# A change to a kernel

A Trainium2 kernel in raw Bass. Each change is traced through the code before it is run; then its result is given, and at the end why.

## The inputs

From the reference program:

~~~python
kernel_name = 'mk_xattn_ffn_d4_seqx_r4_92bfa8'
~~~

The reference program's inputs, by name, type and shape:

~~~text
x: float32 [16, 128, 256]
ctx_1024: float32 [16, 128, 256]
mask_1x1xSxS2_bk0: bool [1, 1, 128, 128]
L0_xattn_Wq: float32 [256, 256]
L0_xattn_bq: float32 [256]
L0_xattn_Wk: float32 [256, 256]
L0_xattn_bk: float32 [256]
L0_xattn_Wv: float32 [256, 256]
L0_xattn_bv: float32 [256]
L0_xattn_Wo: float32 [256, 256]
L0_xattn_bo: float32 [256]
L0_ffn_clip_x: float32 [1]
L0_ffn_clip_down: float32 [1]
L0_ffn_w_gate: float32 [704, 256]
L0_ffn_w_up: float32 [704, 256]
L0_ffn_w_down: float32 [256, 704]
L1_xattn_Wq: float32 [256, 256]
L1_xattn_bq: float32 [256]
L1_xattn_Wk: float32 [256, 256]
L1_xattn_bk: float32 [256]
L1_xattn_Wv: float32 [256, 256]
L1_xattn_bv: float32 [256]
L1_xattn_Wo: float32 [256, 256]
L1_xattn_bo: float32 [256]
L1_ffn_w1: float32 [1024, 256]
L1_ffn_b1: float32 [1024]
L1_ffn_w2: float32 [256, 1024]
L1_ffn_b2: float32 [256]
L2_xattn_Wq: float32 [256, 256]
L2_xattn_bq: float32 [256]
L2_xattn_Wk: float32 [256, 256]
L2_xattn_bk: float32 [256]
L2_xattn_Wv: float32 [256, 256]
L2_xattn_bv: float32 [256]
L2_xattn_Wo: float32 [256, 256]
L2_xattn_bo: float32 [256]
L2_ffn_wi: float32 [1024, 256]
L2_ffn_bi: float32 [1024]
L2_ffn_wo: float32 [256, 1024]
L2_ffn_bo: float32 [256]
L2_ffn_lora_A: float32 [8, 16, 256]
L2_ffn_lora_B: float32 [8, 1024, 16]
L2_ffn_gate_w: float32 [8, 256]
L2_ffn_gate_b: float32 [8]
L3_xattn_q_w: float32 [256, 256]
L3_xattn_k_w: float32 [256, 256]
L3_xattn_norm_w: float32 [256]
L3_xattn_gate_w: float32 [256, 256]
L3_xattn_gate_b: float32 [256]
L3_ffn_Wq: float32 [4, 256, 256]
L3_ffn_bq: float32 [4, 256]
L3_ffn_Wk: float32 [4, 256, 256]
L3_ffn_bk: float32 [4, 256]
L3_ffn_Wv: float32 [4, 256, 256]
L3_ffn_bv: float32 [4, 256]
L3_ffn_Wg1: float32 [256, 128]
L3_ffn_bg1: float32 [128]
L3_ffn_Wg2: float32 [128, 4]
L3_ffn_bg2: float32 [4]
L3_ffn_Wo: float32 [256, 256]
L3_ffn_bo: float32 [256]
~~~

## The kernel

This version passes the check below. Parts that the changes do not touch are left out, as marked.

~~~python
from contextlib import ExitStack
import concourse.bass as bass
from concourse import mybir
F32 = mybir.dt.float32
BF16 = mybir.dt.bfloat16
U8 = mybir.dt.uint8
I32 = mybir.dt.int32
ALU = mybir.AluOpType
ACT = mybir.ActivationFunctionType
AX = mybir.AxisListType
P = 128
NB = 16
D = 256
DC = D // P
# ... lines 15 to 17 left out
NQ = 4
HQ = NH // NQ
NS = 2
TURNS = NB // NS
BANK = 512
# ... lines 23 to 29 left out
class Section:
# ... lines 31 to 34 left out
    def sb(self, name, shape, dt=F32):
        return self.ctx.enter_context(self.nc.sbuf_tensor(f"{self.name}_{name}", shape, dt))
    def ps(self, name, shape, dt=F32):
        return self.ctx.enter_context(self.nc.psum_tensor(f"{self.name}_{name}", shape, dt))
    def sem(self, name):
        s = self.nc.alloc_semaphore(f"{self.name}_{name}")
        self.sems.append(s)
        return s
    def per_stream(self, name):
        return [self.sem(f"{name}{s}") for s in range(NS)]
# ... lines 45 to 52 left out
def arrived(eng, g, *groups):
    for what in groups:
        eng.wait_ge(g.loaded[what], 16 * g.counts[what])
# ... lines 56 to 59 left out
class Turned:
    def __init__(self, sec, banks, jobs):
        self.banks, self.ps, self.sb = banks, sec.sem("turned_ps"), sec.sem("turned_sb")
        self.lots = [jobs[n:n + 4] for n in range(0, len(jobs), 4)]
    def tensor(self, pe, ident):
        for n, lot in enumerate(self.lots):
# ... lines 66 to 70 left out
            mm.then_inc(self.ps, 1)
    def scalar(self, act):
        for n, lot in enumerate(self.lots):
            act.wait_ge(self.ps, n + 1)
# ... lines 75 to 78 left out
    def wait(self, eng):
        eng.wait_ge(self.sb, len(self.lots))
class LayerNorm:
    def __init__(self, sec, g):
# ... lines 83 to 87 left out
        self.s_aggr, self.s_std, self.s_step = sec.sem("ln_aggr"), sec.sem("ln_std"), sec.sem("ln_step")
        self.s_xn = sec.per_stream("xn")
    def vector_start(self, dve):
        for b in range(NB):
            ins = dve.bn_aggr(self.mv[:, b, :], self.g.stats[:, b, :])
# ... lines 93 to 97 left out
        dve.scalar_tensor_tensor(out=self.t1[:, :], in0=var, scalar=LN_EPS, in1=self.r0[:, :], op0=ALU.add,
# ... lines 99 to 103 left out
        dve.scalar_tensor_tensor(out=self.rstd[:, :, 0], in0=self.t2[:, :], scalar=1.5, in1=self.r0[:, :],
                                 op0=ALU.add, op1=ALU.mult).then_inc(self.s_step, 1)
        dve.wait_ge(self.s_step, 4)
    def scalar_start(self, act):
        act.wait_ge(self.s_aggr, 1)
        act.activation(self.std[:, :], self.mv[:, :, 1], ACT.Sqrt, bias=self.g.eps[:, 0:1]).then_inc(self.s_std, 1)
# ... lines 110 to 114 left out
    def vector_stats(self, dve, s, i, s_x):
        dve.wait_ge(s_x[s], i)
        apart(dve, self.g)
        dve.bn_stats(self.g.stats[:, NS * (i - 1) + s, :], tile_of(self.g, i, s))
class Rsqrt:
    STEPS = 12
    def __init__(self, sec, name, width):
# ... lines 122 to 124 left out
        self.s = sec.sem(f"{name}_step")
    def vector(self, dve, src, scale, eps, i):
# ... lines 127 to 131 left out
        link(1, dve.tensor_scalar(v, src, scale, eps, ALU.mult, ALU.add))
        link(2, dve.tensor_scalar(j, v.bitcast(I32), 1, None, ALU.arith_shift_right))
        link(3, dve.tensor_scalar(y.bitcast(I32), j, -1.0, float(0x5F3759DF), ALU.mult, ALU.add))
        for k in (4, 7, 10):
            link(k, dve.tensor_tensor(t, v, y, ALU.mult))
            link(k + 1, dve.scalar_tensor_tensor(out=u, in0=t, scalar=-0.5, in1=y, op0=ALU.mult, op1=ALU.mult))
            link(k + 2, dve.scalar_tensor_tensor(out=y, in0=u, scalar=1.5, in1=y, op0=ALU.add, op1=ALU.mult))
        return y
def tile_of(g, i, s):
    return g.x[:, NS * (i - 1) + s, :]
class Pair:
    def __init__(self, first, v):
        self.first, self.v = first, v
        self.pair = bass.ds(first, NS)
# ... lines 146 to 155 stand in the diff
    pass
def setup(nc, g, a):
    sec = Section(nc, "setup")
    with sec:
        ctx_nat = sec.sb("ctx_nat", [P, NB, D])
        banks = banks_of(sec)
        s_const, s_zero = sec.sem("const"), sec.sem("zero")
        s_ps, s_sb = sec.sem("ctx_ps"), sec.sem("ctx_sb")
        s_ctx = sec.sem("ctx_in")
        flat = [banks[s][n] for n in range(4) for s in range(NS)]
        with sec.block() as block:
# ... lines 167 to 191 left out
            def _(dve):
                dve.memset(g.eps[:, :], LN_EPS).then_inc(s_const, 1)
                dve.memset(g.onesP[:, :], 1.0).then_inc(s_const, 1)
                dve.memset(g.magic[:, :], MAGIC).then_inc(s_const, 1)
                dve.wait_ge(g.loaded["x"], 16)
                for b in range(NB):
                    dve.bn_stats(g.stats[:, b, :], g.x[:, b, :])
# ... lines 199 to 203 left out
                dve.tensor_scalar(g.hidden[:, :], g.mask, 0.0, HIDDEN, ALU.is_equal, ALU.mult)
                for n in range(1, NB, 2):
                    dve.wait_ge(s_ps, n + 1)
                    dve.tensor_copy(g.ctxT[:, n, :, :], flat[n % 8][:, 0:D]
                                    .rearrange("p (c t) -> p c t", c=DC)).then_inc(s_sb, 1)
            @block.scalar
            def _(act):
                for n in range(0, NB, 2):
                    act.wait_ge(s_ps, n + 1)
                    act.copy(g.ctxT[:, n, :, :], flat[n % 8][:, 0:D]
                             .rearrange("p (c t) -> p c t", c=DC)).then_inc(s_sb, 1)
            @block.tensor
            def _(pe):
                pe.wait_ge(s_const, 6)
                for n in range(NB):
# ... lines 219 to 222 left out
                    for c in range(DC):
                        mm = pe.transpose(flat[n % 8][:, c * P:c * P + P], ctx_nat[:, n, c * P:c * P + P],
# ... lines 225 to 228 left out
        self.b, self.s, self.v, self.nth, self.earlier = b, s, v, nth, earlier
# ... lines 230 to 237 left out
class LoopStep:
    def __init__(self, eng, i, odd, known):
        self.eng, self.i, self.odd, self.known = eng, i, odd, known
    def snap(self, factor, plus):
        if (factor, plus) == (1, 0):
            return self.i
        if (factor, plus) not in self.known:
            self.known[factor, plus] = self.eng.snap(factor * self.i + plus)
        return self.known[factor, plus]
    def at(self, k):
        n = self.odd + k
        half = n // 2
        return Seq(2 * self.i + n, n % 2, self.snap(1, half + 1), lambda t: self.snap(NQ, NQ * half + 1 + t),
                   lambda m: self.at(k - m))
def sweep(eng, step, ahead=2, behind=2):
# ... lines 253 to 261 left out
def attention(nc, g, name, kind, w, turned, needs):
    sec = Section(nc, name)
    LAG = 2 if kind == PRUNED else 1
    with sec:
        ln = LayerNorm(sec, g)
        S = [sec.ps(f"scores{n}", [P, BANK]) for n in range(2)]
        T = [sec.ps(f"probsT{n}", [P, BANK]) for n in range(2)]
        F = [sec.ps(f"projected{n}", [P, BANK]) for n in range(2)]
# ... lines 270 to 274 left out
        sbs = lambda nm, shape, dt=F32: [sec.sb(f"{nm}{s}", shape, dt) for s in range(2)]
# ... lines 276 to 287 left out
        s_one = sec.sem("ones_set")
# ... lines 289 to 318 left out
        with sec.block() as block:
            @block.sync
            def _(sp):
                def step(st):
                    new, cur = st.at(2), st.at(0)
                    if new:
                        if cur:
                            sp.wait_ge(s_v_ps[cur.s], cur.v)
                        sp.dma_start(ctxT[new.s][:, :, :], g.ctxT[:, new.b, :, :]).then_inc(s_ctx[new.s], 16)
# ... lines 328 to 330 left out
            def _(pool):
# ... lines 332 to 336 left out
                def step(st):
                    nxt, new = st.at(1), st.at(2)
                    if nxt:
                        s = nxt.s
                        pool.wait_ge(s_k[s], nxt.v)
                        for c in range(DC):
                            pool.tensor_tensor(
                                kbd[s][:, c, :, :], kT[s][:, c, :].unsqueeze(1).to_broadcast([P, HC, P]),
                                g.hmask[:, :].unsqueeze(2).to_broadcast([P, HC, P]), ALU.mult).then_inc(s_kbd[s], 1)
                    if new and kind == MIXED:
                        for n in range(2):
                            pool.wait_ge(s_more[n][new.s], new.v)
                        for n, lot in enumerate(lots):
                            pool.tensor_tensor(mix[new.s][:, lot], mix[new.s][:, lot], mix1[:, lot], ALU.add
                                               ).then_inc(s_mixed[n][new.s], 1)
                    if nxt:
                        pool.wait_ge(ln.s_xn[s], nxt.v)
                        pool.tensor_tensor(g.x[:, nxt.b, :], g.x[:, nxt.b, :], w["bo"], ALU.add
                                           ).then_inc(s_bo[s], 1)
                sweep(pool, step)
            @block.tensor
            def _(pe):
# ... lines 359 to 363 left out
                def turn_x(q):
                    pe.wait_ge(ln.s_xn[q.s], q.v)
                    before = q.earlier(1)
                    if before:
                        pe.wait_ge(s_q[before.s], before.v)
# ... lines 369 to 377 left out
                def project_k(q):
                    before = q.earlier(1)
                    if before:
                        pe.wait_ge(s_v[before.s], before.v)
# ... lines 382 to 386 left out
                    project(F[1], weights(q.s)["Wk"], kv[q.s]).then_inc(s_k_ps[q.s], 1)
                def project_q(q):
# ... lines 389 to 391 left out
                    project(F[0], weights(q.s)["Wq"], xT[q.s]).then_inc(s_q_ps[q.s], 1)
# ... lines 393 to 413 left out
                def turn_probs(q, t):
                    before = q.earlier(1)
                    pe.wait_ge(s_ex[q.s], q.nth(t))
                    if kind == PRUNED:
                        pe.wait_ge(s_rls[q.s], q.nth(t))
                        if t == 0 and before:
                            pe.wait_ge(s_cs[before.s], before.v)
# ... lines 421 to 429 left out
                def values(q, t):
                    before = q.earlier(1)
                    pe.wait_ge(s_pt[q.s], q.nth(t))
                    if t == 0:
# ... lines 434 to 437 left out
                        if before:
                            done = s_x if kind == PRUNED else s_on
                            pe.wait_ge(done[before.s], before.v)
# ... lines 441 to 445 left out
                def turn_out(q):
                    pe.wait_ge(s_on[q.s], q.v)
                    before = q.earlier(1)
                    if before:
                        pe.wait_ge(s_x[before.s], before.v)
# ... lines 451 to 455 left out
                def project_out(q):
# ... lines 457 to 460 left out
                    mm.then_inc(s_y[q.s], 1)
                def step(st):
                    cur, prev, nxt, new, last = st.at(0), st.at(-1), st.at(1), st.at(2), st.at(-LAG)
                    for t in range(NQ):
                        if cur:
                            scores(cur, t)
                        if kind == PRUNED:
                            if last and t < 2:
                                values(last, 2 * t)
                                values(last, 2 * t + 1)
                        elif t < 2:
                            if prev:
                                values(prev, t + 2)
                        elif cur:
                            values(cur, t - 2)
                        if t == 0 and nxt:
                            project_k(nxt)
                        if t == 1:
                            if nxt:
                                project_q(nxt)
                            if kind == PRUNED and prev:
                                pe.wait_ge(s_cs[prev.s], prev.v)
                                pe.transpose(CT, cs[prev.s][:, :], g.ident[:, :]).then_inc(s_csT[prev.s], 1)
                        if t == 2:
                            if last:
                                turn_out(last)
                            if nxt:
                                project_v(nxt)
                        if t == 3:
                            if new:
                                turn_x(new)
                            if last:
                                project_out(last)
                            if kind == PRUNED and prev:
                                pe.wait_ge(s_keep[prev.s], prev.v)
                                pe.matmul(KT, cst2[prev.s][:, :], g.ident[0:NH, 0:NH], start=True,
                                          stop=True).then_inc(s_kT[prev.s], 1)
                        if t == 0 and prev:
                            turn_probs(prev, NQ - 1)
                        if t > 0 and cur:
                            turn_probs(cur, t - 1)
                sweep(pe, step)
            @block.scalar
            def _(act):
# ... lines 505 to 511 left out
                def step(st):
                    cur, prev, nxt, new, last = st.at(0), st.at(-1), st.at(1), st.at(2), st.at(-LAG)
                    for t in range(NQ):
                        if t == 2 and last:
                            act.wait_ge(s_oT_ps[last.s], last.v)
                            act.copy(oT[last.s][:, :, :], two(Y)).then_inc(s_oT[last.s], 1)
                        if t == 3 and new:
                            act.wait_ge(s_xT_ps[new.s], new.v)
                            act.copy(xT[new.s][:, :, :], two(F[0])).then_inc(s_xT[new.s], 1)
                        if cur:
                            act.wait_ge(s_sh[cur.s], cur.nth(t))
                            if kind == PRUNED:
                                for h in range(HQ):
                                    n = t * HQ + h
                                    ex = act.activation(pr[:, t, h, :], pr[:, t, h, :], ACT.Exp, scale=DH ** -0.5,
                                                        accum_out=ls[cur.s][:, n:n + 1])
                            else:
                                ex = act.activation(pr[:, t, :, :], pr[:, t, :, :], ACT.Exp, scale=DH ** -0.5)
                            ex.then_inc(s_ex[cur.s], 1)
                        if t == 0 and prev:
                            copy_probs(prev, NQ - 1)
                        if t > 0 and cur:
                            copy_probs(cur, t - 1)
                        if kind == MIXED and new and t < 2:
                            if t == 0 and cur:
                                act.wait_ge(s_v[cur.s], cur.v)
                            if t == 1 and nxt:
                                act.wait_ge(s_mixed[1][nxt.s], nxt.v)
                            act.activation((mix[new.s], mix1)[t][:, :], g.experts[:, t, :], ACT.Copy,
                                           scale=g.gates[:, new.b, t, :]).then_inc(s_share[t][new.s], 1)
                sweep(act, step)
            @block.vector
            def _(dve):
# ... lines 545 to 547 left out
                def soft(q, t, last_group):
                    s, before = q.s, q.earlier(1)
# ... lines 550 to 555 left out
                    if before:
                        dve.wait_ge(s_tp[before.s], before.nth(t))
# ... lines 558 to 578 left out
                def drop_keys(q):
# ... lines 580 to 590 left out
                    dve.tensor_scalar(m8[s][:, 1, NDROP - 8:8], m8[s][:, 1, NDROP - 8:8], 0.0, -BIG,
                                      ALU.mult, ALU.add).then_inc(s_fill[s], 1)
# ... lines 593 to 605 left out
                def step(st):
                    cur, prev, nxt, new, last = st.at(0), st.at(-1), st.at(1), st.at(2), st.at(-LAG)
                    for t in range(NQ):
# ... lines 609 to 621 left out
                        before = (cur, t - 1) if t > 0 else (prev, NQ - 1)
# ... lines 623 to 628 left out
                        if kind == MIXED and new and 1 <= t <= 2:
                            to = (mix[new.s], mix1)[t - 1][:, :]
                            dve.wait_ge(s_share[t - 1][new.s], new.v)
                            dve.scalar_tensor_tensor(
                                out=to, in0=g.experts[:, t + 1, :], scalar=g.gates[:, new.b, t + 1, :], in1=to,
                                op0=ALU.mult, op1=ALU.add).then_inc(s_more[t - 1][new.s], 1)
# ... lines 635 to 651 left out
                    if last:
                        s = last.s
                        dve.wait_ge(s_y[s], last.v)
                        dve.wait_ge(s_bo[s], last.v)
                        dve.tensor_tensor(g.x[:, last.b, :], Y[:, D:2 * D], g.x[:, last.b, :], ALU.add
                                          ).then_inc(s_x[s], 1)
                        dve.wait_ge(s_x[s], last.v)
# ... lines 659 to 666 left out
def rounded(eng, out, tmp, src, scalar, sem, n, clip=None):
    lo, hi = clip or (-128.0, 127.0)
    eng.tensor_scalar(tmp, src, scalar, MAGIC, ALU.mult, ALU.add).then_inc(sem, 1)
    eng.wait_ge(sem, n + 1)
    eng.tensor_scalar(tmp, tmp, MAGIC + hi, MAGIC + lo, ALU.min, ALU.max).then_inc(sem, 1)
    eng.wait_ge(sem, n + 2)
    eng.tensor_scalar(out, tmp, MAGIC, None, ALU.subtract).then_inc(sem, 1)
    eng.wait_ge(sem, n + 3)
class GlobalMax:
    def __init__(self, sec, name, bank):
        self.ps, self.one = bank, sec.sb(f"{name}_one", [1, 1])
        self.s_row, self.s_one, self.s_all = sec.sem(f"{name}_row"), sec.sem(f"{name}_one"), sec.sem(f"{name}_all")
    def tensor(self, pe, g, col, s_col, n):
        pe.wait_ge(s_col, n)
        pe.transpose(self.ps[0:1, 0:P], col, g.ident[:, :]).then_inc(self.s_row, 1)
# ... lines 682 to 684 left out
    def vector(self, dve):
        dve.wait_ge(self.s_row, 1)
        dve.tensor_reduce(self.one[:, :], self.ps[0:1, 0:P], AX.X, ALU.max).then_inc(self.s_one, 1)
        dve.wait_ge(self.s_all, 1)
        return self.ps[:, P:P + 1]
def fake_quant_ffn(nc, g, w):
    sec = Section(nc, "L0f")
    with sec:
# ... lines 693 to 697 left out
        xqT = sec.sb("xqT", [P, DC, NB * P], BF16)
# ... lines 699 to 702 left out
        s_sc, s_w, s_w2, s_amax, s_col, s_q, s_xq = (sec.sem(n) for n in (
            "scales", "w_steps", "w_rounded", "tile_amax", "amax_col", "q_steps", "xq_ready"))
        s_dr, s_t_ps, s_t_sb, s_row_ps = sec.sem("x_steps"), sec.sem("turned_ps"), sec.sem("turned_sb"), sec.sem("row_ps")
        half_col = sec.sb("amax_cols", [P, 2])
        s_idb = sec.sem("identb")
        with ExitStack() as early:
# ... lines 709 to 717 left out
            with sec.block() as block:
# ... lines 719 to 745 left out
                def _(act):
# ... lines 747 to 749 left out
                    act.activation(act_scale[:, 0:1], w["clip_x"], ACT.Exp, scale=-1.0).then_inc(s_sc, 1)
                    act.activation(act_scale[:, 1:2], w["clip_down"], ACT.Exp, scale=-1.0).then_inc(s_sc, 1)
# ... lines 752 to 764 left out
                def _(dve):
# ... lines 766 to 780 left out
                    for src, out, q in (("gate", sg, wq["gate"]), ("up", su, wq["up"]), ("down", sd, wdq)):
# ... lines 782 to 789 left out
                        dve.tensor_scalar(tmp, tmp, MAGIC, None, ALU.add).then_inc(s_w, 1)
# ... lines 791 to 803 left out
                    dve.tensor_scalar(act_scale[:, 2:4], act_scale[:, 0:2], 1.0, QMAX, ALU.add, ALU.mult).then_inc(s_sc, 1)
# ... lines 805 to 821 left out
        ga = sec.sb("silu_gate", [P, 3, BANK])
        s_gu_ps, s_silu, s_h, s_free, s_mx = (sec.sem(n) for n in ("gate_up_ps", "silu", "h", "banks_free", "h_amax"))
        with sec.block() as block:
            @block.tensor
            def _(pe):
                with pe.Fori(1, NG + 1) as i:
                    for f in range(FC0):
                        k = f % 3
                        pe.wait_ge(s_free, FC0 * i - FC0 + f + 1)
                        for m, n in enumerate(("gate", "up")):
                            for c in range(DC):
                                mm = pe.matmul(banks[2 * k + m][:, :], wT[n][:, c, f * P:f * P + P],
                                               xqT[:, c, bass.ts(i - 1, BANK)], start=(c == 0), stop=(c == DC - 1))
# ... lines 835 to 837 left out
            def _(act):
                with act.Fori(1, NG + 1) as i:
                    for f in range(FC0):
                        act.wait_ge(s_free, FC0 * i - FC0 + f + 1)
                        act.wait_ge(s_gu_ps, FC0 * i - FC0 + f + 1)
                        act.activation(ga[:, f % 3, :], banks[2 * (f % 3)][:, :], ACT.Silu,
                                       scale=sg[:, f:f + 1]).then_inc(s_silu, 1)
            @block.vector
            def _(dve):
                dve.memset(g.pad[0:1, 0:1], 0.0).then_inc(s_free, 3)
                with dve.Fori(1, NG + 1) as i:
                    for f in range(FC0):
                        dve.wait_ge(s_silu, FC0 * i - FC0 + f + 1)
                        dve.scalar_tensor_tensor(out=h[:, f, bass.ts(i - 1, BANK)], in0=banks[2 * (f % 3) + 1][:, :],
# ... lines 852 to 865 left out
        s_hr, s_hc, s_hq, s_y, s_yt, s_x = (sec.sem(n) for n in ("h_scaled", "h_clipped", "hq", "y", "y_scaled", "x_done"))
        with sec.block() as block:
            @block.scalar
            def _(act):
                with act.Fori(1, NB + 1) as i:
                    hb = h[:, :, bass.ts(i - 1, P)]
                    act.activation(hb, hb, ACT.Identity, bias=g.magic[:, 0:1], scale=act_scale[:, 7:8]).then_inc(s_hr, 1)
            @block.vector
            def _(dve):
                with dve.Fori(1, NB // 2 + 1) as i:
# ... lines 876 to 882 left out
                    for s in range(2):
                        b = 2 * i - 2 + s
                        dve.wait_ge(s_y, 2 * i - 1 + s)
                        dve.tensor_tensor(yt[:, s, :], banks[s][:, 0:D], sd_row[:, :], ALU.mult).then_inc(s_yt, 1)
                        dve.wait_ge(s_yt, 2 * i - 1 + s)
                        dve.tensor_tensor(g.x[:, b, :], yt[:, s, :], g.x[:, b, :], ALU.add).then_inc(s_x, 1)
                    dve.wait_ge(s_x, 2 * i)
                    apart(dve, g)
                    for s in range(2):
                        dve.bn_stats(g.stats[:, 2 * i - 2 + s, :], g.x[:, 2 * i - 2 + s, :])
            @block.tensor
            def _(pe):
                with pe.Fori(1, NB // 2 + 1) as i:
                    for s in range(2):
                        pe.wait_ge(s_hq, 2 * i - 1 + s)
                        for f in range(FC0):
                            mm = pe.matmul(banks[s][:, 0:D], hq[:, s, f, :], wdT[:, f, :], start=(f == 0),
                                           stop=(f == FC0 - 1))
                        mm.then_inc(s_y, 1)
def bitlinear_ffn(nc, g, w):
    sec = Section(nc, "L1f")
    F = 1024
# ... lines 905 to 917 stand in the diff
        wsum, wmean, winv = sec.sb("wsum", [P, 2]), sec.sb("wmean", [P, 2]), sec.sb("winv", [P, 2])
        s_f1, s_f2, s_f3, s_fac, s_deq = ([sec.sem(f"{n}{k}") for k in range(2)] for n in (
            "amax_normed", "scale", "inverse", "factor", "dequant"))
        s_am, s_scaled, s_qT_ps, s_qT = ([sec.per_stream(f"{n}{k}_") for k in range(2)] for n in (
            "amax", "scaled", "qT_ps", "qT"))
        s_h_ps, s_h = ([[sec.sem(f"{n}{s}_{m}") for m in range(2)] for s in range(NS)] for n in ("h_ps", "h_pre"))
        s_sq, s_gelu, s_y, s_bo, s_x = (sec.per_stream(n) for n in ("squares", "gelu", "y", "b2_added", "x_done"))
        s_ms, s_nm = sec.sem("mean_square"), sec.sem("minus_magic")
        s_ws, s_wps, s_wst, s_wq = sec.sem("w_sums"), sec.sem("w_mean_ps"), sec.sem("w_steps"), sec.sem("w_rounded")
# ... lines 927 to 933 stand in the diff
            with sec.block() as block:
# ... lines 935 to 941 stand in the diff
                            pe.wait_ge(s_t_sb, k - 5)
                        for m in range(4):
                            mm = pe.transpose(flat[k % 6][:, :].bitcast(BF16)[:, m * P:m * P + P],
                                              blocks[4 * k + m][0], g.identb[:, :])
                        mm.then_inc(s_t_ps, 1)
                @block.scalar
                def _(act):
                    for k in range(len(blocks) // 4):
                        act.wait_ge(s_t_ps, k + 1)
                        for m in range(4):
                            cp = act.copy(blocks[4 * k + m][1], flat[k % 6][:, :].bitcast(BF16)[:, m * P:m * P + P])
                        cp.then_inc(s_t_sb, 1)
                @block.vector
                def _(dve):
                    arrived(dve, g, "L1_ffn")
                    for n in range(2):
# ... lines 958 to 964 stand in the diff
                    dve.wait_ge(s_wst, 2)
                    for n in range(2):
                        src = w[f"w{n + 1}"]
                        rounded(dve, wq[n][:, :, :], src, src, winv[:, n:n + 1], s_wst, 2 + 3 * n, (-1.0, 1.0))
                        dve.memset(g.pad[0:1, n:n + 1], 0.0).then_inc(s_wq, 1)
        with sec.block() as block:
# ... lines 971 to 977 stand in the diff
                            pool.wait_ge(ln.s_xn[s], nxt.v)
                            pool.tensor_tensor(g.x[:, b, :], g.x[:, b, :], w["b2"], ALU.add).then_inc(s_bo[s], 1)
                sweep_pairs(pool, step)
            @block.scalar
            def _(act):
# ... lines 983 to 1013 stand in the diff
                                                    ACT.Identity, bias=nmagic[:, 0:1])
                            cp.then_inc(s_qT[1][s], 1)
                sweep_pairs(act, step)
            @block.vector
            def _(dve):
                arrived(dve, g, "L1_ffn")
                dve.memset(nmagic[:, :], -MAGIC).then_inc(s_nm, 1)
                ln.vector_start(dve)
# ... lines 1022 to 1025 left out
                r0 = rs0.vector(dve, ms[:, :], 1.0, 1e-5, 1)
                def factors(k, r, v):
                    t = tmp[:, k, :]
                    dve.tensor_tensor(t, r, am[:, k, :], ALU.mult).then_inc(s_f1[k], 1)
                    dve.wait_ge(s_f1[k], v)
                    dve.tensor_scalar(t, t, 1e-5, 1.0 / QMAX, ALU.max, ALU.mult).then_inc(s_f2[k], 1)
                    dve.wait_ge(s_f2[k], v)
                    dve.tensor_scalar(deq[:, k, :], t, wmean[:, k:k + 1], None, ALU.mult).then_inc(s_deq[k], 1)
                    dve.reciprocal(fac[:, k, :], t).then_inc(s_f3[k], 1)
# ... lines 1035 to 1041 stand in the diff
                        for s in range(NS):
                            dve.wait_ge(ln.s_xn[s], nxt.v)
                            dve.tensor_reduce(am[:, 0, s:s + 1], ln.xn[s][:, :], AX.X, ALU.max,
                                              apply_absolute_value=True).then_inc(s_am[0][s], 1)
                        for s in range(NS):
                            dve.wait_ge(s_am[0][s], nxt.v)
                        if cur:
                            dve.wait_ge(s_h[1][1], cur.v)
                        factors(0, r0[:, nxt.pair], nxt.v)
                    if cur:
                        for s in range(NS):
# ... lines 1053 to 1116 stand in the diff
                            mm.then_inc(s_y[s], 1)
                sweep_pairs(pe, step)
class TopTwo:
    STEPS = 9
    def __init__(self, sec, name, rows, n):
        self.rows, self.n = rows, n
        self.m, self.c, self.f = sec.sb(f"{name}_m", [rows, 2]), sec.sb(f"{name}_c", [rows, 2, n]), sec.sb(f"{name}_f", [rows, 2])
        self.one, self.rest = sec.sb(f"{name}_one", [rows, 2, n]), sec.sb(f"{name}_rest", [rows, n])
        self.s = sec.sem(f"{name}_step")
    def vector(self, dve, g, lg, i):
# ... lines 1127 to 1132 left out
        for k in range(2):
# ... lines 1134 to 1138 left out
            if k == 0:
                link(5, dve.scalar_tensor_tensor(out=self.rest[:, :], in0=one, scalar=-BIG, in1=lg, op0=ALU.mult,
                                                 op1=ALU.add))
                src = self.rest[:, :]
def lora_ffn(nc, g, w):
    sec = Section(nc, "L2f")
    E, R, F = 8, 16, 1024
    FC = F // P
    with sec:
        ln = LayerNorm(sec, g)
        bank = banks_of(sec)
        sbs = lambda nm, shape, dt=F32: [sec.sb(f"{nm}{s}", shape, dt) for s in range(NS)]
        wiT, woT, bT = sec.sb("wiT", [P, DC, F]), sec.sb("woT", [P, FC, D]), sec.sb("loraBT", [P, F])
        agT = sec.sb("loraA_gateT", [P, DC, P + E])
        bo2 = sec.sb("bo2", [P, D])
        xT, lg, dl = sbs("xT", [P, DC, P]), sbs("logits", [P, E]), sbs("dl", [P, E + 1])
        tk = [TopTwo(sec, f"top{s}", P, E) for s in range(NS)]
        den, vs = sbs("den", [P, 2]), sbs("vs", [P, 1])
        diff = sbs("diff", [P, E])
        ta, tb = sbs("ta", [P, 2, P]), sbs("taT", [P, 2, P])
        u1, u2, hs = sbs("u1", [P, 4, P]), sbs("u2", [P, 4, P]), sbs("hs", [P, FC, P])
        y = sbs("y", [P, D])
# ... lines 1161 to 1166 left out
        (s_xT_ps, s_xT, s_t_ps, s_lg, s_dl, s_e, s_vs, s_diff, s_ta, s_taT_ps, s_taT, s_u_ps, s_v_ps, s_u1, s_r1,
         s_u2, s_hs, s_y_ps, s_y, s_x, s_den) = (sec.per_stream(n) for n in (
             "xT_ps", "xT", "lora_ps", "logits", "shifted", "exp", "val_sum", "mask_diff", "masked", "maskedT_ps",
             "maskedT", "first_ps", "second_ps", "first", "first_relu", "second", "hidden", "y_ps", "y", "x_done",
             "den"))
        s_bo2 = sec.sem("bo2")
        with sec.block() as block:
            @block.tensor
            def _(pe):
# ... lines 1176 to 1178 left out
                with pe.Fori(1, TURNS + 1) as i:
                    nth = [pe.snap(2 * i - 1 + t) for t in range(2)]
# ... lines 1181 to 1247 left out
            def _(pool):
                arrived(pool, g, "L2_ffn")
                pool.tensor_tensor(bo2[:, :], w["bo"], w["bo"], ALU.add).then_inc(s_bo2, 1)
            @block.vector
            def _(dve):
# ... lines 1253 to 1255 left out
                with dve.Fori(1, TURNS + 1) as i:
# ... lines 1257 to 1259 left out
                    for s in range(NS):
                        t_ps = bank[s][2]
                        dve.wait_ge(s_t_ps[s], i)
                        dve.tensor_tensor(lg[s][:, :], t_ps[:, P:P + E], w["gate_b"], ALU.add).then_inc(s_lg[s], 1)
# ... lines 1264 to 1276 left out
                    for s in range(NS):
                        dve.wait_ge(s_e[s], i)
                        dve.tensor_reduce(den[s][:, 0:1], dl[s][:, 0:E], AX.X, ALU.add).then_inc(s_den[s], 1)
# ... lines 1280 to 1282 left out
                        dve.scalar_tensor_tensor(out=vs[s][:, :], in0=dl[s][:, E:E + 1], scalar=1.0, in1=den[s][:, 1:2],
                                                 op0=ALU.add, op1=ALU.mult).then_inc(s_vs[s], 1)
                    bi = lambda t: w["bi"][:, 4 * t:4 * t + 4].unsqueeze(2).to_broadcast([P, 4, P])
                    ps = lambda s, t: bank[s][t][:, :].rearrange("p (m t) -> p m t", m=4)
                    for s in range(NS):
                        for t in range(2):
                            dve.wait_ge(s_u_ps[s], nth[t])
                            dve.tensor_tensor(hs[s][:, 4 * t:4 * t + 4, :], ps(s, t), bi(t), ALU.add).then_inc(s_u1[s], 1)
                    for s in range(NS):
                        for t in range(2):
                            u = (u1, u2)[t][s]
                            dve.wait_ge(s_v_ps[s], nth[t])
                            dve.tensor_tensor(u[:, :, :], ps(s, t), bi(t), ALU.add).then_inc(s_u2[s], 1)
# ... lines 1296 to 1300 left out
                    for s in range(NS):
                        dve.wait_ge(s_y_ps[s], i)
                        dve.tensor_tensor(y[s][:, :], bank[s][3][:, 0:D], bo2[:, :], ALU.add).then_inc(s_y[s], 1)
                        dve.wait_ge(s_y[s], i)
                        dve.wait_ge(s_vs[s], i)
                        dve.scalar_tensor_tensor(out=tile_of(g, i, s), in0=y[s][:, :], scalar=vs[s][:, 0:1],
                                                 in1=tile_of(g, i, s), op0=ALU.mult, op1=ALU.add).then_inc(s_x[s], 1)
                    for s in range(NS):
                        ln.vector_stats(dve, s, i, s_x)
def gated_attention(nc, g, w, ctx_dram):
    sec = Section(nc, "L3a")
    SCALE = D ** -0.5
    with sec:
        ln = LayerNorm(sec, g)
        bank = banks_of(sec)
        sbs = lambda nm, shape, dt=F32: [sec.sb(f"{nm}{s}", shape, dt) for s in range(NS)]
        qk, gwT = sec.sb("qk", [P, DC, D]), sec.sb("gate_wT", [P, DC, D])
        mem, memT = sbs("mem", [P, D]), sbs("memT", [P, DC, P])
        ss, rs = sec.sb("ss", [P, NS]), Rsqrt(sec, "rs", NS)
# ... lines 1320 to 1326 left out
        s_qk_ps, s_qk, s_sq = sec.sem("qk_ps"), sec.sem("qk"), sec.sem("sumsq")
# ... lines 1328 to 1332 left out
        with sec.block() as block:
            @block.sync
            def _(sp):
# ... lines 1336 to 1338 left out
                with sp.Fori(1, TURNS) as i:
                    for s in range(NS):
                        sp.wait_ge(s_h[s], i)
# ... lines 1342 to 1344 left out
            def _(pe):
# ... lines 1346 to 1354 left out
                with pe.Fori(1, TURNS + 1) as i:
# ... lines 1356 to 1391 left out
                    for s in range(NS):
# ... lines 1393 to 1395 left out
                        pe.matmul(bank[s][0][:, 0:D], pT[s][:, 1, :], mem[s][:, :], start=False, stop=True
                                  ).then_inc(s_h[s], 1)
            @block.scalar
            def _(act):
# ... lines 1400 to 1404 left out
                with act.Fori(1, TURNS + 1) as i:
                    for s in range(NS):
                        act.wait_ge(ln.s_xn[s], i)
                        act.activation(sq[s][:, :], ln.xn[s][:, :], ACT.Square, accum_out=ss[:, s:s + 1]).then_inc(s_sq, 1)
# ... lines 1409 to 1417 left out
                    for s in range(NS):
                        act.wait_ge(s_z[s], i)
                        act.activation(z[s][:, :], z[s][:, :], ACT.Exp, scale=-1.0).then_inc(s_ez[s], 1)
                    for s in range(NS):
                        act.wait_ge(s_nb[s], i)
                        act.activation(lgt[s][:, :, :], lgt[s][:, :, :], ACT.Exp, bias=mx[s][:, 1:2], scale=SCALE,
                                       accum_out=den[s][:, 0:1]).then_inc(s_p[s], 1)
# ... lines 1425 to 1428 left out
            def _(dve):
                arrived(dve, g, "L3_xattn")
                ln.vector_start(dve)
                with dve.Fori(1, TURNS + 1) as i:
                    for s in range(NS):
                        ln.vector_apply(dve, s, i)
                    dve.wait_ge(s_sq, NS * i)
# ... lines 1436 to 1439 left out
                    for s in range(NS):
                        dve.wait_ge(s_z_ps[s], i)
                        dve.tensor_tensor(z[s][:, :], bank[s][2][:, 0:D], w["gate_b"], ALU.add).then_inc(s_z[s], 1)
                    for s in range(NS):
                        dve.wait_ge(s_l_ps[s], i)
                        dve.tensor_tensor(lgt[s][:, :, :], bank[s][1][:, 0:D].rearrange("p (k t) -> p k t", k=2),
                                          g.causal[:, :, :], ALU.add).then_inc(s_lg[s], 1)
# ... lines 1447 to 1450 left out
                    for s in range(NS):
                        dve.wait_ge(s_ez[s], i)
                        dve.tensor_scalar(z[s][:, :], z[s][:, :], 1.0, None, ALU.add).then_inc(s_ap1[s], 1)
# ... lines 1454 to 1458 left out
                    for s in range(NS):
                        dve.wait_ge(s_rd[s], i)
                        dve.wait_ge(s_al[s], i)
                        dve.wait_ge(s_h[s], i)
# ... lines 1463 to 1467 left out
                        dve.tensor_tensor(d[s][:, :], d[s][:, :], ln.xn[s][:, :], ALU.add).then_inc(s_d3[s], 1)
                        dve.wait_ge(s_d3[s], i)
                        dve.tensor_tensor(tile_of(g, i, s), d[s][:, :], tile_of(g, i, s), ALU.add).then_inc(s_x[s], 1)
                    for s in range(NS):
                        ln.vector_stats(dve, s, i, s_x)
def expert_gates(nc, g, w):
    sec = Section(nc, "L3g")
    E, HID = 4, 128
    with sec:
        ln = LayerNorm(sec, g)
        bank = banks_of(sec)
# ... lines 1479 to 1484 left out
        s_mr, s_ps, s_pool, s_hid_ps, s_hid, s_lg_ps, s_lg, s_e, s_st, s_g_ps = (sec.sem(n) for n in (
# ... lines 1486 to 1488 left out
        s_corr = sec.sem("correction")
        with sec.block() as block:
            @block.tensor
            def _(pe):
# ... lines 1493 to 1509 left out
                pe.matmul(bank[0][3][:, 0:NB * E], g.onesP[0:NB, :], dg[:, :, :], start=True, stop=True).then_inc(s_g_ps, 1)
            @block.scalar
            def _(act):
# ... lines 1513 to 1515 left out
                act.activation(hid[:, :], bank[0][1][0:HID, 0:NB], ACT.Relu, bias=w["bg1"][:, 0:1]).then_inc(s_hid, 1)
# ... lines 1517 to 1519 left out
            def _(dve):
# ... lines 1521 to 1532 left out
                dve.tensor_tensor(lg[:, :], bank[0][2][0:NB, 0:E], w["bg2"][0:NB, :], ALU.add).then_inc(s_lg, 1)
# ... lines 1534 to 1537 left out
                dve.tensor_scalar(sw[:, 2:3], sw[:, 1:2], 1.0, None, ALU.add).then_inc(s_st, 1)
# ... lines 1539 to 1544 left out
                dve.scalar_tensor_tensor(out=wt[:, 1, :], in0=tk.one[:, 1, :], scalar=sw[:, 3:4], in1=wt[:, 0, :],
                                         op0=ALU.mult, op1=ALU.add).then_inc(s_st, 1)
# ... lines 1547 to 1552 left out
    sec = Section(nc, "loads")
# ... lines 1554 to 1558 left out
def finish(nc, g, out):
    sec = Section(nc, "finish")
    with sec:
        s_out = sec.sem("out")
# ... lines 1563 to 1571 left out
        def sb(name, shape, dt=F32):
            return scope[-1].enter_context(nc.sbuf_tensor(name, shape, dt))
# ... lines 1574 to 1594 left out
        g.stats = sb("stats", [P, NB, 6])
# ... lines 1596 to 1598 left out
        g.order, g.hidden, g.identb = sb("order", [P, 8]), sb("hidden", [P, P], BF16), sb("identb", [P, P], BF16)
        g.gates = sb("gates", [P, NB, 4, 1])
        g.mask = load("mask", "mask", [P, P], a["mask_1x1xSxS2_bk0"].rearrange("a b q k -> (a b q) k"), U8)
        g.eps, g.magic, g.onesP = sb("eps", [P, 1]), sb("magic", [P, 1]), sb("onesP", [P, P])
# ... lines 1603 to 1694 left out
~~~

## The check

Each version is built for the chip and then run in the instruction-level simulator with its race detector on. The run must end, and the outputs must be finite and agree with the reference within bounds. A version can fail by a data race, a semaphore race, a deadlock, NaN or inf, wrong values, a read of memory that it has not written, or a refusal by the build. The simulator fills memory that was never written with NaN and refuses most reads of bytes that still belong to an earlier tile.

## Change 1, to the kernel above

~~~diff
--- before.py
+++ after.py
@@ -146,10 +146,13 @@
     def b(self, s):
         return self.first + s
 def sweep_pairs(eng, step):
-    step(None, Pair(0, 1))
-    with eng.Fori(1, TURNS) as i:
-        step(Pair(NS * i - NS, i), Pair(NS * i, eng.snap(i + 1)))
-    step(Pair(NB - NS, TURNS), None)
+    pairs = [Pair(NS * n, n + 1) for n in range(TURNS)]
+    step(None, None, pairs[0])
+    step(None, pairs[0], pairs[1])
+    with eng.Fori(1, TURNS - 1) as i:
+        step(*(Pair(NS * (i + n), eng.snap(i + n + 1) if n >= 0 else i) for n in (-1, 0, 1)))
+    step(pairs[-2], pairs[-1], None)
+    step(pairs[-1], None, None)
 def banks_of(sec):
     return [[sec.ps(f"bank{s}_{n}", [P, BANK]) for n in range(4)] for s in range(NS)]
 class Globals:
@@ -905,13 +908,16 @@
     FC = F // P
     with sec:
         ln = LayerNorm(sec, g)
-        H, XT = ([sec.ps(f"{n}{m}", [P, BANK]) for m in range(2)] for n in ("hidden", "x_turned"))
-        T2 = [[sec.ps(f"h_turned{s}_{m}", [P, BANK]) for m in range(2)] for s in range(NS)]
+        H, T2 = ([[sec.ps(f"{n}{s}_{m}", [P, BANK]) for m in range(2)] for s in range(NS)] for n in (
+            "hidden", "h_turned"))
+        XT = [T2[s][1][:, 0:D] for s in range(NS)]
         sbs = lambda nm, shape, dt=F32: [sec.sb(f"{nm}{s}", shape, dt) for s in range(NS)]
         w1T, w2T = sec.sb("w1T", [P, DC, F], BF16), sec.sb("w2T", [P, FC, D], BF16)
         xs, xqT = sbs("xs", [P, D]), sbs("xqT", [P, DC, P], BF16)
         hh, hs = sbs("h", [P, F]), sbs("hs", [P, F])
         hqT = sbs("hqT", [P, FC, P], BF16)
+        hp, junk, deq_old = sbs("hp", [P, F]), sbs("junk", [P, F]), sec.sb("dequant_old", [P, NS])
+        s_dq = sec.sem("dequant_old")
         am, fac, deq, tmp = (sec.sb(n, [P, 2, NS]) for n in ("am", "factor", "dequant", "tmp"))
         ss, ms, nmagic, warm = sec.sb("ss", [P, NS]), sec.sb("ms", [P, NB]), sec.sb("nmagic", [P, 1]), sec.sb("warm", [P, 1])
         rs0, rs1 = Rsqrt(sec, "rs0", NB), Rsqrt(sec, "rs1", NS)
@@ -927,7 +933,7 @@
         with ExitStack() as early:
             wq = [early.enter_context(nc.sbuf_tensor(f"L1f_w{n}q", [P, 8, D] if n == 0 else [P, DC, F], BF16))
                   for n in range(2)]
-            flat = T2[0] + T2[1] + H
+            flat = T2[0] + T2[1] + H[0]
             blocks = [(wq[0][:, f, c * P:c * P + P], w1T[:, c, f * P:f * P + P]) for c in range(DC) for f in range(FC)]
             blocks += [(wq[1][:, c, f * P:f * P + P], w2T[:, f, c * P:c * P + P]) for f in range(FC) for c in range(DC)]
             s_t_ps, s_t_sb = sec.sem("turned_ps"), sec.sem("turned_sb")
@@ -935,7 +941,7 @@
                 @block.tensor
                 def _(pe):
                     pe.wait_ge(s_ws, 2)
-                    pe.matmul(XT[0][:, 0:2], g.onesP[:, :], wsum[:, :], start=True, stop=True).then_inc(s_wps, 1)
+                    pe.matmul(H[1][0][:, 0:2], g.onesP[:, :], wsum[:, :], start=True, stop=True).then_inc(s_wps, 1)
                     pe.wait_ge(s_wq, 2)
                     for k in range(len(blocks) // 4):
                         if k >= 6:
@@ -958,7 +964,7 @@
                         dve.tensor_reduce(wsum[:, n:n + 1], w[f"w{n + 1}"], AX.XY, ALU.add,
                                           apply_absolute_value=True).then_inc(s_ws, 1)
                     dve.wait_ge(s_wps, 1)
-                    dve.tensor_scalar(wmean[:, :], XT[0][:, 0:2], 1.0 / (F * D), 1e-5, ALU.mult,
+                    dve.tensor_scalar(wmean[:, :], H[1][0][:, 0:2], 1.0 / (F * D), 1e-5, ALU.mult,
                                       ALU.max).then_inc(s_wst, 1)
                     dve.wait_ge(s_wst, 1)
                     dve.reciprocal(winv[:, :], wmean[:, :]).then_inc(s_wst, 1)
@@ -971,7 +977,7 @@
             @block.gpsimd
             def _(pool):
                 arrived(pool, g, "L1_ffn")
-                def step(cur, nxt):
+                def step(old, cur, nxt):
                     if nxt:
                         for s in range(NS):
                             b = nxt.b(s)
@@ -983,31 +989,36 @@
                 ln.scalar_start(act)
                 act.wait_ge(s_nm, 1)
                 act.activation(warm[:, :], nmagic[:, :], ACT.Gelu)
-                def step(cur, nxt):
-                    if cur:
+                def step(old, cur, nxt):
+                    if old:
                         for s in range(NS):
-                            act.wait_ge(s_h[s][1], cur.v)
-                            act.activation(hh[s][:, :], hh[s][:, :], ACT.Gelu).then_inc(s_gelu[s], 1)
-                        for s in range(NS):
-                            act.wait_ge(s_gelu[s], cur.v)
-                            act.activation(hs[s][:, :], hh[s][:, :], ACT.Square, accum_out=ss[:, s:s + 1]
-                                           ).then_inc(s_sq[s], 1)
+                            act.wait_ge(s_fac[1], old.v)
+                            act.activation(hs[s][:, :], hh[s][:, :], ACT.Identity, bias=g.magic[:, 0:1],
+                                           scale=fac[:, 1, s:s + 1]).then_inc(s_scaled[1][s], 1)
                     if nxt:
                         for s in range(NS):
                             act.wait_ge(s_fac[0], nxt.v)
                             act.activation(xs[s][:, :], ln.xn[s][:, :], ACT.Identity, bias=g.magic[:, 0:1],
                                            scale=fac[:, 0, s:s + 1]).then_inc(s_scaled[0][s], 1)
+                    if cur:
+                        for s in range(NS):
+                            act.wait_ge(s_h[s][1], cur.v)
+                            if old:
+                                act.wait_ge(s_scaled[1][s], old.v)
+                            act.activation(hh[s][:, :], hp[s][:, :], ACT.Gelu).then_inc(s_gelu[s], 1)
+                    if nxt:
                         for s in range(NS):
                             act.wait_ge(s_qT_ps[0][s], nxt.v)
-                            act.activation(xqT[s][:, :, :], XT[s][:, 0:D].rearrange("p (c t) -> p c t", c=DC),
+                            act.activation(xqT[s][:, :, :], XT[s].rearrange("p (c t) -> p c t", c=DC),
                                            ACT.Identity, bias=nmagic[:, 0:1]).then_inc(s_qT[0][s], 1)
                     if cur:
                         for s in range(NS):
-                            act.wait_ge(s_fac[1], cur.v)
-                            act.activation(hs[s][:, :], hh[s][:, :], ACT.Identity, bias=g.magic[:, 0:1],
-                                           scale=fac[:, 1, s:s + 1]).then_inc(s_scaled[1][s], 1)
+                            act.wait_ge(s_gelu[s], cur.v)
+                            act.activation(junk[s][:, :], hh[s][:, :], ACT.Square, accum_out=ss[:, s:s + 1]
+                                           ).then_inc(s_sq[s], 1)
+                    if old:
                         for s in range(NS):
-                            act.wait_ge(s_qT_ps[1][s], cur.v)
+                            act.wait_ge(s_qT_ps[1][s], old.v)
                             for m in range(2):
                                 cp = act.activation(hqT[s][:, 4 * m:4 * m + 4, :],
                                                     T2[s][m][:, :].rearrange("p (c t) -> p c t", c=4),
@@ -1035,7 +1046,13 @@
                     dve.wait_ge(s_f3[k], v)
                     dve.tensor_tensor(fac[:, k, :], fac[:, k, :], r, ALU.mult).then_inc(s_fac[k], 1)
                     dve.wait_ge(s_deq[k], v)
-                def step(cur, nxt):
+                def take_h(q, s):
+                    for m in range(2):
+                        dve.wait_ge(s_h_ps[s][m], q.v)
+                        dve.scalar_tensor_tensor(out=hp[s][:, m * BANK:(m + 1) * BANK], in0=H[s][m][:, :],
+                                                 scalar=deq[:, 0, s:s + 1], in1=w["b1"][:, m * BANK:(m + 1) * BANK],
+                                                 op0=ALU.mult, op1=ALU.add).then_inc(s_h[s][m], 1)
+                def step(old, cur, nxt):
                     if nxt:
                         for s in range(NS):
                             ln.vector_norm(dve, s, nxt.b(s))
@@ -1053,64 +1070,58 @@
                             dve.wait_ge(s_gelu[s], cur.v)
                             dve.tensor_reduce(am[:, 1, s:s + 1], hh[s][:, :], AX.X, ALU.max,
                                               apply_absolute_value=True).then_inc(s_am[1][s], 1)
+                    if nxt:
+                        take_h(nxt, 0)
+                    if old:
+                        dve.tensor_copy(deq_old[:, :], deq[:, 1, :]).then_inc(s_dq, 1)
+                        dve.wait_ge(s_dq, old.v)
+                    if cur:
                         for s in range(NS):
                             dve.wait_ge(s_am[1][s], cur.v)
                             dve.wait_ge(s_sq[s], cur.v)
                         factors(1, rs1.vector(dve, ss[:, :], 1.0 / F, 1e-5, cur.v), cur.v)
                     if nxt:
+                        take_h(nxt, 1)
+                    if old:
                         for s in range(NS):
-                            if cur:
-                                dve.wait_ge(s_scaled[1][s], cur.v)
-                            for m in range(2):
-                                dve.wait_ge(s_h_ps[s][m], nxt.v)
-                                dve.scalar_tensor_tensor(out=hh[s][:, m * BANK:(m + 1) * BANK], in0=H[m][:, :],
-                                                         scalar=deq[:, 0, s:s + 1],
-                                                         in1=w["b1"][:, m * BANK:(m + 1) * BANK],
-                                                         op0=ALU.mult, op1=ALU.add).then_inc(s_h[s][m], 1)
-                    if cur:
-                        for s in range(NS):
-                            b = cur.b(s)
-                            dve.wait_ge(s_y[s], cur.v)
-                            dve.wait_ge(s_bo[s], cur.v)
+                            b = old.b(s)
+                            dve.wait_ge(s_y[s], old.v)
+                            dve.wait_ge(s_bo[s], old.v)
                             dve.scalar_tensor_tensor(out=g.x[:, b, :], in0=T2[s][0][:, 0:D],
-                                                     scalar=deq[:, 1, s:s + 1], in1=g.x[:, b, :], op0=ALU.mult,
+                                                     scalar=deq_old[:, s:s + 1], in1=g.x[:, b, :], op0=ALU.mult,
                                                      op1=ALU.add).then_inc(s_x[s], 1)
                         for s in range(NS):
-                            dve.wait_ge(s_x[s], cur.v)
+                            dve.wait_ge(s_x[s], old.v)
                             apart(dve, g)
-                            dve.bn_stats(g.stats[:, cur.b(s), :], g.x[:, cur.b(s), :])
+                            dve.bn_stats(g.stats[:, old.b(s), :], g.x[:, old.b(s), :])
                 sweep_pairs(dve, step)
             @block.tensor
             def _(pe):
-                def hidden(q, s, before):
-                    pe.wait_ge(s_qT[0][s], q.v)
-                    for m in range(2):
-                        if before:
-                            pe.wait_ge(s_h[1 - s][m], before.v)
-                        for c in range(DC):
-                            mm = pe.matmul(H[m][:, :], xqT[s][:, c, :], w1T[:, c, m * BANK:(m + 1) * BANK],
-                                           start=(c == 0), stop=(c == DC - 1))
-                        mm.then_inc(s_h_ps[s][m], 1)
-                def step(cur, nxt):
+                def step(old, cur, nxt):
                     if nxt:
                         for s in range(NS):
                             pe.wait_ge(s_scaled[0][s], nxt.v)
                             for c in range(DC):
                                 mm = pe.transpose(XT[s][:, c * P:c * P + P], xs[s][:, c * P:c * P + P], g.ident[:, :])
                             mm.then_inc(s_qT_ps[0][s], 1)
-                        hidden(nxt, 0, cur)
-                    if cur:
                         for s in range(NS):
-                            pe.wait_ge(s_scaled[1][s], cur.v)
+                            pe.wait_ge(s_qT[0][s], nxt.v)
+                            for m in range(2):
+                                if cur:
+                                    pe.wait_ge(s_h[s][m], cur.v)
+                                for c in range(DC):
+                                    mm = pe.matmul(H[s][m][:, :], xqT[s][:, c, :], w1T[:, c, m * BANK:(m + 1) * BANK],
+                                                   start=(c == 0), stop=(c == DC - 1))
+                                mm.then_inc(s_h_ps[s][m], 1)
+                    if old:
+                        for s in range(NS):
+                            pe.wait_ge(s_scaled[1][s], old.v)
                             for f in range(FC):
                                 mm = pe.transpose(T2[s][f // 4][:, f % 4 * P:f % 4 * P + P],
                                                   hs[s][:, f * P:f * P + P], g.ident[:, :])
                             mm.then_inc(s_qT_ps[1][s], 1)
-                    if nxt:
-                        hidden(nxt, 1, nxt)
-                    if cur:
                         for s in range(NS):
-                            pe.wait_ge(s_qT[1][s], cur.v)
+                            pe.wait_ge(s_qT[1][s], old.v)
                             for f in range(FC):
                                 mm = pe.matmul(T2[s][0][:, 0:D], hqT[s][:, f, :], w2T[:, f, :], start=(f == 0),
                                                stop=(f == FC - 1))
~~~

### Trace

1. The hunks in the diff's order:
   - `sweep_pairs`: the two-stage sweep becomes a three-stage one, `step(old, cur, nxt)`.
   - PSUM: `H` becomes four banks, `T2` stays at four, and `XT[s]` becomes an alias of `T2[s][1][:, 0:D]`.
   - New SBUF names are `hp`, `junk` and `deq_old`, with the new semaphore `s_dq`.
   - Weight phase: `flat` takes `H[0]`, and the mean matmul moves to `H[1][0]`.
   - Pool: the signature only.
   - ACT: the scaling of `hs` moves to `old`, Gelu goes `hp` to `hh`, Square goes to `junk`, and the `hqT` copy is for `old`.
   - DVE: `take_h` writes `hp` from `H[s][m]`. `deq_old` is copied before `factors(1)`. The residual update is for `old`.
   - PE: XT transposes, then both hidden streams for `nxt`, then T2 transposes and the output product for `old`.

2. Sweep values, with TURNS = 8. The two leading steps give (–, –, p0) and (–, p0, p1). `eng.Fori(1, TURNS - 1)` gives i = 1..6. At i=1: old is first 0, v 1; cur is 2, v 2; nxt is 4, v 3. At i=3: old 4, v 3; cur 6, v 4; nxt 8, v 5. At i=6: old 10, v 6; cur 12, v 7; nxt 14, v 8. Then come (p6, p7, –) and (p7, –, –). Each pair is old, cur and nxt exactly once, so the counts are right.

3. PSUM space: `H` 4 plus `T2` 4 is 8 banks of 2 KiB, exactly what the chip has. The old layout was 2 + 2 + 4 = 8. In the weight phase, `flat` uses T2 and `H[0]`, six banks matching `k % 6`, and `H[1][0]` is outside them.

4. SBUF: `hp` and `junk` add 4 × 4 KiB = 16 KiB per partition plus 8 bytes. The other tensors are partly left out, so no total can be formed.

5. Is `XT` safe in `T2[s][1]`? PE writes XT(nxt) after the previous step's `pe.wait_ge(s_qT[1][s], old.v)`, which follows ACT's read of `T2[s][1]`. Later, the `old` transposes overwrite XT only after PE passed `pe.wait_ge(s_qT[0][s], nxt.v)`, so ACT has read it. The output product writes only `T2[s][0]`. These waits close the alias.

6. `H[s][m]`: PE waits `s_h[s][m] >= cur.v` before rewriting, and that is incremented by `take_h`'s read. `hp[s]`: DVE rewrites it after waiting `s_gelu[s] >= cur.v` for both streams, so ACT has finished reading. First write before first read: `take_h(p0)` runs in step 0, and Gelu(p0) waits `s_h[s][1] >= 1` in step 1.

7. `hh[s]`: ACT's Gelu(cur) waits `s_scaled[1][s] >= old.v`, covering the scaling read. DVE's absolute maximum of old precedes `s_fac[1]`, on which the scaling waited. `fac[:, 1]`: DVE rewrites it only after `s_gelu[s] >= cur.v`, which is behind `s_scaled[1][s] >= old.v` on ACT. `ss` and `junk`: DVE waited on `s_sq` before `s_fac[1]`, so ACT's next Square follows both. `hs`: rewritten after ACT waited on `s_qT_ps[1][s]` for the pair before.

8. `deq_old`: `tensor_copy` reads `deq[:, 1, :]` before `factors(1, ..., cur.v)` overwrites it, and `dve.wait_ge(s_dq, old.v)` sees one increment per old, 1..8. The residual then uses the old pair's factor. That is correct.

9. Deadlock in a middle step: DVE makes fac[0](nxt), ACT makes `xs`, and PE transposes. ACT does Gelu(cur), then `xqT`, and PE fills `H[0]` and `H[1]`. `take_h(nxt, 0)` needs only those. ACT's Square follows `xqT`, and DVE's `s_sq` wait comes after. The `s_h[s][m] >= cur.v` waits were met in the previous step. The old work needs only `s_fac[1]` from the previous step and Pool's `s_bo[s]`. No cycle is found.

10. Who orders PE's rewrite of `T2[s][0]` after DVE's read of the output product there? The read is `in0=T2[s][0][:, 0:D]` in the residual update. The rewrite is the next pair's `pe.transpose(T2[s][f // 4]...)`, guarded by `pe.wait_ge(s_scaled[1][s], old.v)`. In the version before, that count led through `s_fac[1]` to DVE work issued after the previous residual. Now `factors(1, cur)` stands before the residual of `old` in the same DVE step, so `s_fac[1]` no longer covers it.

11. Middle step i=3: PE first waits `s_scaled[0][s] >= 5`. ACT's `xs` needs `s_fac[0] >= 5`. DVE issues that factor after the previous step's residual and its `dve.wait_ge(s_x[s], old.v)`. So while `nxt` exists, the XT wait orders the rewrite by a detour.

12. Drain step (p6, p7, –): `nxt` is None, so PE skips that whole block. Its first wait is `s_scaled[1][0] >= 7`. ACT increments it after `s_fac[1] >= 7`, which DVE reached at i=6 in `factors(1, p6)`, before `take_h(p7, 1)` and before the residual of p5 with `s_y[s] >= 6`. ACT has no wait on `s_x` or anything later from DVE before that scaling. PE can therefore begin transposing p6 into `T2[0][0]` after its own p5 product, while DVE still has to read that product. The p5 product itself is followed by no PE wait on `s_x`.

13. Step (p7, –, –) repeats it: PE waits `s_scaled[1][s] >= 8`, met from `factors(1, p7)`, which precedes the residual of p6. Here, too, nothing orders the read of `T2[s][0]` with the transpose write. PE and DVE on one bank and the same quadrants, unordered, are what the Trainium skill's page "PSUM — Partial Sum Buffer" calls a collision hazard to be guarded by semaphore.

14. Remaining places: `xqT` and `hqT` are rewritten only after a later PE transpose has signalled. The skill's TensorE page says matmuls complete in program order, which closes those. `g.x` of old is guarded by `s_bo` and `s_x`.

15. Weighing: the steady loop is ordered, but both drain steps lose the wait chain that came with `nxt`. The missing order holds in every run, so the race detector should report PE's transpose write against DVE's read of `T2[s][0]`. Wrong values would need an unlucky timing, and a lack of SBUF space is the remaining unknown. The forecast is a data race.

Verdict before the run: it fails with a data race (chance of passing: 6 in 100).

### Result

The version failed with a data race.

~~~text
PsumBankConflict: PSUM bank conflict (core 0): PE WRITE(L1f_h_turned0_0) and the earlier DVE READ(L1f_h_turned0_0) both use PSUM bank 4, partitions 0-31, and nothing orders them: the earlier instruction is DVE instruction #1468 and engine PE is only synchronized with DVE instructions through #1465.
Prior Instruction I-4231 : DVE TensorScalarPtr out=[dt.float32@x_all_set:R[DVE_tmp_4229][[4096, 128], [1, 256]]] in=[dt.float32@L1f_h_turned0_0_set:[[512, 128], [1, 256]], dt.float32@L1f_dequant_old_set:[[2, 128], [1, 1]], dt.float32@x_all_set:R[DVE_tmp_4229][[4096, 128], [1, 256]]] op0=AluOpType.mult reverse0=False op1=AluOpType.add reverse1=False apply_transpose=False is_tensor_scalar_addr=False is_scalar_tensor_tensor=True is_tensor_tensor_scan=False negate_second_output=False  update:S[L1f_x_done0]++1
Current Instruction I-4438 :  PE Matmult wait:S[L1f_scaled1_0]>=7 out=[dt.float32@L1f_h_turned0_0_set:[[512, 128], [1, 128]]] in=[dt.float32@ident_set:[[128, 128], [1, 128]], dt.float32@L1f_hs0_set:[[1024, 128], [1, 128]]] start_tensor_calc=True stop_tensor_calc=True is_transpose=True tile_size=(128, 128) tile_position=(0, 0) 
~~~

## Trying a fix

Step 12 found it. PE's transpose after `L1f_scaled1_0` >= 7 meets DVE's read of `L1f_h_turned0_0` in instruction #1468, while PE knows DVE only through #1465. Step 13's final step has the same gap. Both streams need a wait on the previous residual's `s_x`.

~~~diff
--- before.py
+++ after.py
@@ -1117,4 +1117,6 @@
                         for s in range(NS):
                             pe.wait_ge(s_scaled[1][s], old.v)
+                            if not nxt:
+                                pe.wait_ge(s_x[s], old.v - 1)
                             for f in range(FC):
                                 mm = pe.transpose(T2[s][f // 4][:, f % 4 * P:f % 4 * P + P],
~~~

In the two drain steps PE now waits for `s_x[s]` >= 6 and >= 7, so DVE has read the earlier product before `T2[s][0]` is rewritten. Those residuals need only earlier PE products and ACT work that does not depend on the waiting transposes, so no cycle appears. The next `s_x` increment follows `s_y` from behind the wait. Steady steps keep their detour through `xs`. A hidden fault in the last steps, such as one in the values, remains the risk. Chance of passing: 90 in 100.

The patched version passed the check.

The run confirms that no reported race remains and that the added wait, which each stream meets in both drain steps, brings no deadlock; the patched version was not run on a chip. The patch cures the fault and keeps the three-stage sweep. It gives up the drain-step overlap of stream `s`'s transposes with its previous residual, even for those into `T2[s][1]`. The forecast's "need only earlier PE products and ACT work" is too narrow: each residual also waits for Pool's `s_bo[s]`.

## Why change 1 failed

Two engines that use one PSUM bank in the same 32-partition quadrant need an order between them, whatever the bytes. The check's message applies this rule, and the Trainium skill's PSUM page gives it. Before the change, `factors(1, ...)` came after the previous residual in DVE's order, so `s_scaled[1]` alone protected the transpose.

The skill's page states that a chip does not arbitrate, raises `PSUM_COLLISION` and mostly returns wrong data to colliding readers. On trn2 the results can therefore be wrong when the accesses overlap, or when the transpose overwrites the product first (not run).

The trace in hindsight. The forecast was right. Step 12 decided it, with step 10 naming the lost order and step 11 showing why the loop escapes. The space doubt of step 4 is settled, since the version was built and ran as far as the conflict. Step 13's second drain conflict was not reached by the failing run; the repair's wait for 7 covers it. Steps 5 to 9 found no other fault, and the patched version keeps those lines unchanged.

To carry over. When a software pipeline gains a stage, recheck each reuse of a PSUM bank or an SBUF buffer in the drain steps with the `nxt` branch removed: a wait there may be the only one ordering a later write after another engine's read, especially if a factor was moved ahead of that read.
